# Conditioned gated-recurrence block followed by a top-2 routed expert feed-forward layer

A Trainium2 kernel in raw Bass, and a series of changes to it. Each change is traced through the code, then its result is given.

The first phase conditions four batches of 512 tokens with exponential weighted sums, runs a gated recurrence, picks two of eight experts per token and scatters the rows into `slots`, which has 640 places per expert. The second phase, `experts`, loops over the eight experts. Weight chunks alternate between two halves of `raw1` and `raw2`, ScalarE and VectorE split weights and activations into high and low parts, and TensorE accumulates the output in `ps_y`. ScalarE and VectorE scale the token tiles of `ps_y` into `y`, and GpSimd adds them to the output rows by indirect DMA. Each engine runs its own program for both phases, and counting semaphores alone order the engines; an expert with at most 512 rows takes a narrow body and any other a wide one.

## The inputs

The reference program's inputs, by name, type and shape:

~~~text
x: float32 [4, 512, 512]
fside_BxSxS_0: float32 [4, 512, 512]
cond_512: float32 [4, 128]
L0_cond_w: float32 [512]
L0_cond_u: float32 [512]
L0_attn_W_in: float32 [512, 512]
L0_attn_b_in: float32 [512]
L0_attn_W_decay: float32 [512, 512]
L0_attn_b_decay: float32 [512]
L0_attn_W_gate: float32 [512, 512]
L0_attn_b_gate: float32 [512]
L0_attn_W_out: float32 [512, 512]
L0_attn_b_out: float32 [512]
L0_attn_decay_bias: float32 [512]
L0_cond2_w: float32 [512]
L0_cond2_u: float32 [512]
L0_ffn_Wg: float32 [512, 8]
L0_ffn_w1: float32 [8, 512, 2048]
L0_ffn_w2: float32 [8, 2048, 512]
~~~

## The kernel

This version passes the check below. Parts that the changes do not touch are left out, as marked.

~~~python
from contextlib import ExitStack
import math
import concourse.bass as bass
from concourse import mybir
F32 = mybir.dt.float32
F32R = mybir.dt.float32r
BF16 = mybir.dt.bfloat16
I32 = mybir.dt.int32
U32 = mybir.dt.uint32
ALU = mybir.AluOpType
ACT = mybir.ActivationFunctionType
AX = mybir.AxisListType
P = 128
B, T, C = 4, 512, 512
CT = C // P
TT = T // P
NE, DFF, TOPK = 8, 2048, 2
CAP = math.ceil(1.25 * B * T * TOPK / NE)
ST = CAP // P
ROW = C + NE + 1
NO_TOKEN = 1 << 20
CAPV, DEN_MIN = 30.0, 1e-8
MD2_MIN = 1e-10
FT = DFF // P
FC = 4
NC = FT // FC
W1C, W2C, U1C, U2C, BIN, BGATE, BOUT, BDEC, DBIAS = range(9)
GATE_TILES = [(m, e) for m in range(3) for e in range(CT)]
IN_PSUM = 4
Z_COPIES = len(GATE_TILES) - IN_PSUM
UNITS = [(c, b, p) for c, b in ((0, 0), (0, 1), (1, 0), (0, 2), (1, 1), (0, 3), (1, 2), (1, 3)) for p in range(2)]
RATIO_BUFFER = {(0, 0): 0, (0, 1): 1, (1, 0): 0, (0, 2): 0, (1, 1): 1, (0, 3): 1, (1, 2): 0, (1, 3): 0}
def unit_no(c, b, p):
    return UNITS.index((c, b, p))
class Steps:
    def __init__(self, eng, sem, base):
        self.eng, self.sem, self.base, self.n = eng, sem, base, 0
    def mark(self, ins):
        ins.then_inc(self.sem, 1)
        self.n += 1
    def wait(self):
        self.eng.wait_ge(self.sem, self.base + self.n)
    def do(self, ins):
        self.mark(ins)
        self.wait()
def build_program(nc, x, fside, cond, w1c, u1c, W_in, b_in, W_decay, b_decay, W_gate, b_gate,
                  W_out, b_out, decay_bias, w2c, u2c, Wg, w1, w2, out):
    slots = nc.dram_tensor("slots", ((NE + 1) * CAP, ROW), F32, kind="Internal").ap()
    out_rows = out.rearrange("b t c -> (b t) c")
    with ExitStack() as ctx:
        def sb(name, shape, dt=F32):
            return ctx.enter_context(nc.sbuf_tensor(name, shape, dt))
# ... lines 53 to 55 left out
        with ExitStack() as early:
            cond_buffers = [early.enter_context(nc.sbuf_tensor(name, [P, 2, CT, T], F32)) for name in ("kT", "ek", "ekv")]
# ... lines 58 to 60 left out
        load_sems = [ctx.enter_context(nc.semaphore(name)) for name in (
            "weights_in", "rows_in", "w1_high", "w1_low", "w2_high", "w2_low",
            *(f"first_rows_in_{i}" for i in range(ST - 1)))]
        count_sem = ctx.enter_context(nc.semaphore("count_done"))
# ... lines 65 to 72 left out
        def _(sp):
            first["sync"](sp)
            second["sync"](sp)
        @block.gpsimd
        def _(pool):
            first["gpsimd"](pool)
            second["gpsimd"](pool)
        @block.tensor
        def _(pe):
            first["tensor"](pe)
            second["tensor"](pe)
        @block.scalar
        def _(act):
            first["scalar"](act)
            second["scalar"](act)
        @block.vector
        def _(dve):
            first["vector"](dve)
            second["vector"](dve)
def load_chunk(sp, sem, raw1, raw2, w1, w2, e, c):
    hidden = slice(c * FC * P, (c + 1) * FC * P)
    sp.dma_start(raw1, w1[bass.ds(e, 1), :, hidden].rearrange("o (t p) f -> p (o t) f", p=P)).then_inc(sem, 16)
    sp.dma_start(raw2, w2[bass.ds(e, 1), hidden, :].rearrange("o (t p) n -> p (o t) n", p=P)).then_inc(sem, 16)
def first_pieces(place0):
    raw1, raw2, w1h, w1l, w2h, w2l = place0
    return ([(raw1[:, 0, :, n * P:(n + 1) * P], w1h[:, n], w1l[:, n], 0) for n in range(2)] +
            [(raw2[:, 0, 0], w2h[:, 0], w2l[:, 0], 1)])
def conditioning_and_routing(nc, ctx, phase, ident, counts, s_count, rows, cond_buffers, place0, load_sems,
# ... lines 101 to 103 left out
    def sb(name, shape, dt=F32):
        return phase.enter_context(nc.sbuf_tensor(name, shape, dt))
    def ps(name, shape, dt=F32):
        return phase.enter_context(nc.psum_tensor(name, shape, dt))
    def sem(name):
        return ctx.enter_context(nc.semaphore(name))
# ... lines 110 to 198 left out
    N_V = 9
    N_VEC = N_V + 1
    ROUTE_STEPS = 15 + 2 * TT
    REC_STEPS = 1 + CT
    vec_cond = z_gate[:, 0, :]
    vec_rows = z_gate[0:N_V * CT, 1, 0:P]
    def col(b, c, ct):
        at = b * (2 * CT) + c * CT + ct
        return slice(at, at + 1)
    def sync_program(sp):
        def load_f(b):
            sp.dma_start(f_rows[:], fside[b].rearrange("(i p) c -> p i c", p=P)).then_inc(s_f_in, 16)
        def load_x(b):
            sp.dma_start(x_rows, x[b].rearrange("(i p) c -> p i c", p=P)).then_inc(s_x_in, 16)
        def store(b):
            sp.wait_ge(s_ev_x2, TT * (b + 1))
            sp.dma_start(out_rows[b * T:(b + 1) * T].rearrange("(i p) c -> p i c", p=P), x_rows).then_inc(s_x2_out, 16)
        def load_w(n):
            sp.dma_start(wm[:, n], (W_in, W_decay, W_gate, W_out)[n].rearrange("(t p) n -> p t n", p=P)).then_inc(s_w, 16)
        def clear_slots(first, last):
            for e in range(first, last):
                sp.dma_start(slots[e * CAP:(e + 1) * CAP, :].rearrange("(p i) c -> p i c", i=ST),
                             r2_rows[:, 0:1, :].to_broadcast([P, ST, ROW])).then_inc(s_init, 16)
        for h in range(2):
            half = slice(h * C // 2, (h + 1) * C // 2)
            sp.dma_start(f_rows[:, :, half], fside[0].rearrange("(i p) c -> p i c", p=P)[:, :, half]).then_inc(s_f_in if h else s_f_half, 16)
        sp.wait_ge(s_vec, 16 * N_VEC)
        load_x(0)
        sp.wait_ge(s_f_tp, CT)
        load_f(1)
        for n in range(4):
            load_w(n)
        sp.dma_start(wg[:], Wg.rearrange("(t p) e -> p t e", p=P)).then_inc(s_w, 16)
        sp.wait_ge(s_x_tp, CT)
        load_x(1)
# ... lines 234 to 237 left out
        sp.wait_ge(s_f_tp, 3 * CT)
        load_f(3)
        store(0)
        sp.wait_ge(s_x2_out, 16)
        load_x(2)
        store(1)
        sp.wait_ge(s_x2_out, 32)
        load_x(3)
        sp.wait_ge(s_bwd, 2 * (unit_no(1, B - 2, 1) + 1))
        sp.wait_ge(s_eukv, unit_no(1, B - 2, 1) + 1)
        load_chunk(sp, load_sems[0], place0[0][:, 0], place0[1][:, 0], w1, w2, 0, 0)
        store(2)
        sp.wait_ge(s_bwd, 2 * len(UNITS))
        sp.wait_ge(s_eukv, len(UNITS))
        sp.wait_ge(load_sems[0], 32)
        load_chunk(sp, load_sems[0], place0[0][:, 1], place0[1][:, 1], w1, w2, 0, 1)
        store(3)
        sp.wait_ge(s_x2_out, 16 * B)
        sp.wait_ge(s_disp, 16 * (1 + TT * TOPK * B))
        for i in range(ST):
            sp.dma_start(rows[:, i], slots[i * P:(i + 1) * P]).then_inc(load_sems[6 + i] if i < ST - 1 else load_sems[1], 16)
        sp.wait_ge(s_init, 16 * NE)
    def gpsimd_program(pool):
        g = nc.gpsimd
        setup = Steps(pool, s_pool_setup, 0)
        setup.mark(g.memset(zeros[:], 0.0))
        setup.mark(g.memset(ident[:], 0.0))
        setup.mark(g.memset(lower[:], 1.0))
        setup.do(g.memset(ones[:], 1.0))
        setup.mark(g.affine_select(out=ident[:], in_=ident[:], compare_op=ALU.not_equal, fill=1.0, base=0,
                                   pattern=[[-1, P]], channel_multiplier=1))
# ... lines 269 to 272 left out
        setup.mark(g.iota(token_no[:], [[P, B * TT]], base=0, channel_multiplier=1))
        g.memset(carry[:], 0.0).then_inc(s_consts, 1)
        def ek_products(b, p):
            pool.wait_ge(s_ek, 2 * b + p + 1)
            g.tensor_tensor(ekv[:, b % 2, 2 * p], ek[:, b % 2, 2 * p], kT[:, b % 2, 2 * p], ALU.mult)
            g.tensor_tensor(ekv[:, b % 2, 2 * p + 1], ek[:, b % 2, 2 * p + 1], kT[:, b % 2, 2 * p + 1],
                            ALU.mult).then_inc(s_ekv, 1)
        def products(u):
            c, b, p = UNITS[u]
            pool.wait_ge(s_euk, u + 1)
            g.tensor_tensor(eukv[:, p, 0], euk[:, p, 0], kT[:, b % 2, 2 * p], ALU.mult)
            g.tensor_tensor(eukv[:, p, 1], euk[:, p, 1], kT[:, b % 2, 2 * p + 1], ALU.mult).then_inc(s_eukv, 1)
        def own_add(u):
            r = u % 2
            pool.wait_ge(s_num, 2 * u + 2)
            pool.wait_ge(s_eukv, u + 1)
            pool.dma_start(sums[r][:, :, 0], eukv[:, r], accum_op=ALU.add).then_inc(s_own[r], 16)
        def newton(u):
# ... lines 291 to 297 left out
            last.then_inc(s_newton, 1)
        def dispatch(b, first, last):
            pool.wait_ge(s_dest, b + 1)
            pool.wait_ge(s_init, 16 * NE)
            pool.wait_ge(s_disp, 16)
            for i in range(first, last):
                pool.wait_ge(s_ev_r2, TT * b + i + 1)
                for k in range(TOPK):
                    pool.indirect_dma_start(
# ... lines 307 to 311 left out
        pool.dma_start(slots[0:CAP, :].rearrange("(p i) c -> p i c", i=ST),
                       r2_rows[:, 0:1, :].to_broadcast([P, ST, ROW])).then_inc(s_disp, 16)
        products(0)
        ek_products(0, 1)
# ... lines 316 to 378 left out
    def tensor_program(pe):
        pe.wait_ge(s_pool_setup, 8)
        def vec_turn():
            pe.wait_ge(s_vec, 16 * N_VEC)
            nc.tensor.transpose(ps_small[:, 0:N_V * CT], vec_rows, ident[0:N_V * CT, 0:N_V * CT]).then_inc(s_vt, 1)
        def transpose_f(b, ct):
            if ct == 0:
                pe.wait_ge(s_f_in if b else s_f_half, 16 * (b + 1))
            if b == 0 and ct == CT // 2:
                pe.wait_ge(s_f_in, 16)
# ... lines 389 to 440 left out
        def x2_row(b, i):
            if i == 0:
                pe.wait_ge(s_x2, CT * (b + 1))
                if b >= 1:
                    pe.wait_ge(s_ev_r2, TT * b)
            elif b < B - 1:
                pe.wait_ge(s_ev_x2, TT * b + i)
            elif i >= 2:
                pe.wait_ge(s_ev_x2, TT * b + i - 1)
            for ct in range(CT):
                last = nc.tensor.transpose(x2_bank(b, i)[:, ct * P:(ct + 1) * P], xT[:, b % 2, ct, i * P:(i + 1) * P], ident[:])
            last.then_inc(s_to_x2, 1)
        def r2_row(b, i):
            if i == 0:
                pe.wait_ge(s_r2, b + 1)
                pe.wait_ge(s_ev_x2, TT * (b + 1))
            else:
                pe.wait_ge(s_ev_r2, TT * b + i)
            for ct in range(CT):
                last = nc.tensor.transpose(r2_bank(b, i)[:, ct * P:(ct + 1) * P], sig[:, ct, i * P:(i + 1) * P], ident[:])
            last.then_inc(s_to_r2, 1)
# ... lines 462 to 470 left out
        def logits_tile(ct):
            if ct == 0:
                pe.wait_ge(s_num, 2 * len(UNITS))
            pe.wait_ge(s_r2, B + ct)
            if ct == 0:
# ... lines 476 to 481 left out
        def r2_tile(ct):
            if ct == 0:
                pe.wait_ge(s_x2, CT * (B - 1) + 2)
                pe.wait_ge(s_ev_x2, TT * (B - 1))
                pe.wait_ge(s_ev_r2, TT * (B - 1))
                pe.wait_ge(s_k, CT * B)
            pe.wait_ge(s_r2, B + ct)
            for i in range(TT):
                last = nc.tensor.transpose(r2_bank(B - 1, i)[:, ct * P:(ct + 1) * P], sig[:, ct, i * P:(i + 1) * P], ident[:])
                if ct == CT - 1:
                    last.then_inc(s_to_r2, 1)
        def logits(b):
            pe.wait_ge(s_r2, b + 1)
            if b >= 1:
                pe.wait_ge(s_dest, b)
            for i in range(TT):
                for ct in range(CT):
# ... lines 499 to 501 left out
        def places(b):
            pe.wait_ge(s_sel, b + 1)
            for i in range(TT):
                nc.tensor.matmul(ps_pos[:, i, :], lower[:], sel[:, i, :], start=True, stop=False)
                for j in range(i):
                    nc.tensor.matmul(ps_pos[:, i, :], ones[:], sel[:, j, :], start=False, stop=False)
                last = nc.tensor.matmul(ps_pos[:, i, :], ones[:], carry[:], start=False, stop=True)
            last.then_inc(s_pos, 1)
# ... lines 510 to 527 left out
        pe.wait_ge(s_consts, 2)
        pe.wait_ge(s_w, 16 * 5)
        gate_begin(0)
        gate_begin(1)
# ... lines 532 to 629 left out
        project_tile(2)
        r2_row(2, 3)
        project_tile(3)
        logits_tile(0)
        logits_tile(1)
        logits_tile(2)
        logits_tile(3)
        r2_tile(0)
        r2_tile(1)
        places(3)
        r2_tile(2)
        r2_tile(3)
        pe.wait_ge(s_dest, B)
        nc.tensor.matmul(ps_count, ones[:], carry[:], start=True, stop=True).then_inc(s_count, 1)
        x2_row(3, 0)
        x2_row(3, 1)
        x2_row(3, 2)
        x2_row(3, 3)
        pe.wait_ge(s_ev_r2, TT * B)
    def scalar_program(act):
        a = nc.scalar
        def f_tile(b, ct):
            act.wait_ge(s_f_tp, CT * b + ct + 1)
            if b >= 2 and ct % 2 == 0:
                act.wait_ge(s_bwd, 2 * (unit_no(1, b - 2, ct // 2) + 1))
                act.wait_ge(s_eukv, unit_no(1, b - 2, ct // 2) + 1)
            a.activation(ek[:, b % 2, ct], ps_f[:], ACT.Relu, scale=-1.0, bias=cap_k[:])
            a.activation(kT[:, b % 2, ct], ps_f[:], ACT.Copy).then_inc(s_k, 1)
        def ek_exp(b, p):
            act.wait_ge(s_k, CT * b + 2 * p + 2)
            pair = ek[:, b % 2, 2 * p:2 * p + 2]
            a.activation(pair, pair, ACT.Exp, scale=-1.0, bias=cap_k[:]).then_inc(s_ek, 1)
        def own(u):
            c, b, p = UNITS[u]
# ... lines 664 to 674 left out
        def first_sums(u):
            c, b, p = UNITS[u]
            for i in range(2):
                act.wait_ge(s_bwd, 2 * u + i + 1)
                a.activation(sums[p][:, i, :, 0], sums[p][:, i, :, 0], ACT.Copy,
                             scale=inv_md2[:, col(b, c, 2 * p + i)]).then_inc(s_first, 1)
        def first_reciprocal(u):
            r = u % 2
            act.wait_ge(s_den, u + 1)
            act.wait_ge(s_eukv, u + 1)
            a.activation(euk[:, r], sums[r][:, :, 1], ACT.Ln).then_inc(s_ln, 1)
            act.wait_ge(s_ln, u + 1)
            a.activation(euk[:, r], euk[:, r], ACT.Exp, scale=-1.0).then_inc(s_rec, 1)
        def copy_x(b, ct):
            act.wait_ge(s_x_tp, CT * b + ct + 1)
            if b >= 2 and ct == 0:
                act.wait_ge(s_sig2, b - 1)
            a.activation(xT[:, b % 2, ct], ps_x[:], ACT.Copy).then_inc(s_xT, 1)
        def gate_source(k):
            m, e = GATE_TILES[k]
            return (z_in, z_dec, z_gate)[m], (vec[:, BIN, e:e + 1], bdec[:, e:e + 1], vec[:, BGATE, e:e + 1])[m], e
        def gate_sum(b, k):
            if k == 0 and b >= 1:
                act.wait_ge(s_wo, CT * b)
            z, bias, e = gate_source(k)
            act.wait_ge(s_mm, 12 * b + k + 1)
            a.activation(z[:, e], ps_mm[:, k % 3, :], ACT.Identity, bias=bias).then_inc(s_z, 1)
        def gate_inputs(b):
            act.wait_ge(s_z, Z_COPIES * b + CT)
            a.activation(z_in[:], z_in[:], ACT.Silu)
            act.wait_ge(s_z, Z_COPIES * (b + 1))
            a.activation(z_dec[:], z_dec[:], ACT.Sigmoid).then_inc(s_dec, 1)
        def gate_sigmoid(b, k):
            z, bias, e = gate_source(k)
            act.wait_ge(s_mm, 12 * b + k + 1)
            a.activation(z[:, e], ps_mm[:, k % 3, :], ACT.Sigmoid, bias=bias).then_inc(s_gates, 1)
# ... lines 711 to 718 left out
        def sigmoid_x2(b):
            act.wait_ge(s_x2, CT * (b + 1))
            act.wait_ge(s_r1, b + 2)
            a.activation(sig[:], xT[:, b % 2], ACT.Sigmoid).then_inc(s_sig2, 1)
# ... lines 723 to 729 left out
        def exponentials():
            act.preload_act_table_set("natural_log_exp_and_others")
        def x2_row(b, i):
            if i == 0:
                act.wait_ge(s_x_tp, CT * min(b + 2, B))
                act.wait_ge(s_x2_out, 16 * b)
            act.wait_ge(s_to_x2, TT * b + i + 1)
            a.activation(x_rows[:, i], x2_bank(b, i), ACT.Copy).then_inc(s_ev_x2, 1)
        def r2_row(b, i):
            if i == 0:
                act.wait_ge(s_init, 16 * NE)
                act.wait_ge(s_disp, 16 * (1 + TT * TOPK * min(b, B - 2)))
            act.wait_ge(s_to_r2, TT * b + i + 1)
            a.activation(rows_of(b)[:, i, 0:C], r2_bank(b, i), ACT.Copy).then_inc(s_ev_r2, 1)
        def probabilities(b):
            act.wait_ge(s_shift, b + 1)
            a.activation(pe_[:], pe_[:], ACT.Exp).then_inc(s_pexp, 1)
        setup = Steps(act, s_setup_a, 0)
        def ew_exp():
            act.wait_ge(s_setup_v, 3)
            setup.do(a.activation(ew[:], vec[:, W1C:W2C + 1, :], ACT.Exp))
            setup.do(a.activation(ew[:], ew[:], ACT.Exp, scale=-1.0))
        def tf_exp():
            act.wait_ge(s_setup_v, 6)
            setup.do(a.activation(tf[:], tf[:], ACT.Exp, scale=-1.0))
        def ownb():
            act.wait_ge(s_setup_v, SETUP_MD2)
            setup.do(a.activation(own_bias[:, 0:B * 2 * CT], one_md2[:], ACT.Ln))
            a.activation(own_bias[:], own_bias[:], ACT.Identity, scale=-1.0, bias=cap_k[:]).then_inc(s_consts, 1)
        act.preload_act_table_set("natural_log_exp_and_others")
        act.dma_start(vec_cond[:], cond.rearrange("b d -> (b d)").partition_broadcast(P)).then_inc(s_vec, 16)
# ... lines 761 to 956 left out
        exponentials()
        act.wait_ge(load_sems[0], 32)
        act.wait_ge(s_bwd, 2 * len(UNITS))
        for raw, high, _, which in first_pieces(place0):
            a.activation(high, raw, ACT.Copy).then_inc(load_sems[2 + 2 * which], 1)
        probabilities(3)
        r2_row(3, 0)
# ... lines 964 to 970 left out
    def vector_program(dve):
# ... lines 972 to 1003 left out
        dve.wait_ge(s_template, 1)
        v.memset(r2_rows[:, 0, C + NE:ROW].bitcast(U32), NO_TOKEN).then_inc(s_template, 1)
        def backward(u):
            c, b, p = UNITS[u]
# ... lines 1008 to 1011 left out
            for i in range(2):
                ct = 2 * p + i
                v.tensor_tensor_scan(sums[p][:, i, 1, ::-1], d0(b, c, ct, T), ek[:, b % 2, ct, ::-1], 0.0, ALU.mult, ALU.add)
                v.tensor_tensor_scan(sums[p][:, i, 0, ::-1], d0(b, c, ct, T), ekv[:, b % 2, ct, ::-1], 0.0,
                                     ALU.mult, ALU.add).then_inc(s_bwd, 1)
        def fold(u):
            c, b, p = UNITS[u]
# ... lines 1019 to 1044 left out
        def first_half():
            dve.wait_ge(s_sig1, 1)
            dve.wait_ge(s_ratio, unit_no(0, 0, 0) + 1)
            v.scalar_tensor_tensor(out=ratio_of(0, 0)[:, 0:2], in0=ratio_of(0, 0)[:, 0:2], scalar=neg_scale[:, 0:1],
                                   in1=sig[:, 0:2], op0=ALU.mult, op1=ALU.mult).then_inc(s_r1_half, 1)
        def first_out(b):
            dve.wait_ge(s_sig1, b + 1)
            dve.wait_ge(s_ratio, unit_no(0, b, 1) + 1)
            part = slice(2 if b == 0 else 0, CT)
            v.scalar_tensor_tensor(out=ratio_of(0, b)[:, part], in0=ratio_of(0, b)[:, part], scalar=neg_scale[:, b:b + 1],
                                   in1=sig[:, part], op0=ALU.mult, op1=ALU.mult).then_inc(s_r1, 1)
        def decay_inputs(b):
            dve.wait_ge(s_dec, b + 1)
            v.scalar_tensor_tensor(out=z_in[:], in0=z_dec[:], scalar=1.0, in1=z_in[:],
                                   op0=ALU.subtract, op1=ALU.mult).then_inc(s_rec_steps, 1)
        def states(b):
            dve.wait_ge(s_rec_steps, REC_STEPS * b + 1)
            for e in range(CT):
                v.tensor_tensor_scan(z_in[:, e], z_dec[:, e], z_in[:, e], 0.0, ALU.mult, ALU.subtract).then_inc(s_rec_steps, 1)
        def products_y(b):
            for e in range(CT):
                dve.wait_ge(s_rec_steps, REC_STEPS * b + 2 + e)
                dve.wait_ge(s_gates, CT * b + e + 1)
                v.tensor_tensor(z_gate[:, e], z_gate[:, e], z_in[:, e], ALU.mult).then_inc(s_y, 1)
        def residual(b):
            for e in range(CT):
                dve.wait_ge(s_wo, CT * b + e + 1)
                v.scalar_tensor_tensor(out=xT[:, b % 2, e], in0=bank(e), scalar=vec[:, BOUT, e:e + 1],
                                       in1=xT[:, b % 2, e], op0=ALU.add, op1=ALU.add).then_inc(s_x2, 1)
        def second_out(b):
            dve.wait_ge(s_sig2, b + 1)
            dve.wait_ge(s_ratio, unit_no(1, b, 1) + 1)
            v.scalar_tensor_tensor(out=sig[:], in0=ratio_of(1, b), scalar=neg_scale[:, b:b + 1], in1=sig[:],
                                   op0=ALU.mult, op1=ALU.mult).then_inc(s_r2, 1)
        def residual_tile(e):
            b = B - 1
            dve.wait_ge(s_wo, CT * b + e + 1)
            v.scalar_tensor_tensor(out=xT[:, b % 2, e], in0=bank(e), scalar=vec[:, BOUT, e:e + 1],
                                   in1=xT[:, b % 2, e], op0=ALU.add, op1=ALU.add).then_inc(s_x2, 1)
        def second_out_tile(ct):
            b = B - 1
            dve.wait_ge(s_sig2, B + ct)
            dve.wait_ge(s_ratio, unit_no(1, b, ct // 2) + 1)
            v.scalar_tensor_tensor(out=sig[:, ct], in0=ratio_of(1, b)[:, ct], scalar=neg_scale[:, b:b + 1], in1=sig[:, ct],
                                   op0=ALU.mult, op1=ALU.mult).then_inc(s_r2, 1)
# ... lines 1090 to 1108 left out
        def place(b, st):
            dve.wait_ge(s_init, 16 * NE)
            dve.wait_ge(s_disp, 16 * (1 + TT * TOPK * min(b, B - 2)))
            if b == B - 1:
                dve.wait_ge(s_mm, len(GATE_TILES) * B)
            st.mark(v.tensor_copy(rows_of(b)[:, :, C + NE:ROW].bitcast(U32),
                                  token_no[:, b * TT:(b + 1) * TT].rearrange("p (i o) -> p i o", o=1)))
# ... lines 1116 to 1126 left out
            st.do(v.tensor_reduce(dest_f[:], slot_t[:], AX.X, ALU.add))
            v.tensor_tensor(dest[:, b % 2], dest_f[:], top_f[:], ALU.add).then_inc(s_dest, 1)
            assert st.n == ROUTE_STEPS, st.n
        dve.wait_ge(s_pool_setup, 8)
# ... lines 1131 to 1234 left out
        select(3, routing[3])
        def first_low(n):
            raw, high, low, which = first_pieces(place0)[n]
            dve.wait_ge(load_sems[2 + 2 * which], n + 1 if which == 0 else 1)
            v.tensor_tensor(low, raw, high.bitcast(F32), ALU.subtract).then_inc(load_sems[3 + 2 * which], 1)
        first_low(0)
        place(3, routing[3])
        dve.wait_ge(s_count, 1)
        v.tensor_scalar(counts[:], ps_count, 1.0, float(CAP), ALU.max, ALU.min).then_inc(s_count, 1)
        dve.wait_ge(s_count, 2)
        first_low(1)
        first_low(2)
        dve.wait_ge(s_ev_r2, TT * B)
    return {"sync": sync_program, "gpsimd": gpsimd_program, "tensor": tensor_program,
            "scalar": scalar_program, "vector": vector_program}
def experts(nc, ctx, ident, counts, rows, s_count, place0, load_sems, slots, out_rows, w1, w2):
    def sb(name, shape, dt=F32):
        return ctx.enter_context(nc.sbuf_tensor(name, shape, dt))
    def ps(name, shape, dt=F32):
        return ctx.enter_context(nc.psum_tensor(name, shape, dt))
    def sem(name):
        return ctx.enter_context(nc.semaphore(name))
    raw1, raw2, w1h, w1l, w2h, w2l = place0
    xh, xl = sb("xh", [P, CT, CAP], F32R), sb("xl", [P, CT, CAP], F32R)
    next_xh, next_xl = sb("next_xh", [P, CT, CAP], F32R), sb("next_xl", [P, CT, CAP], F32R)
    hh, hl = sb("hh", [P, 2, CAP], F32R), sb("hl", [P, 2, CAP], F32R)
    y = sb("y", [P, ST, C])
    gate, next_gate = sb("gate", [P, ST]), sb("next_gate", [P, ST])
    token, next_token = sb("token", [P, ST], U32), sb("next_token", [P, ST], U32)
    ps_h = ps("ps_h", [P, 2, 512])
    ps_t = ps("ps_t", [P, CT, P])
    ps_y = ps("ps_y", [P, ST, C])
    s_w, s_rows, s_wh1, s_wl1, s_wh2, s_wl2 = load_sems[:6]
    s_first_rows = load_sems[6:]
    s_next, s_next_gate, s_next_token = sem("next_rows_in"), sem("next_gate_ready"), sem("next_token_ready")
    s_tp, s_xh, s_xl = sem("rows_transposed2"), sem("x_high"), sem("x_low")
    s_h, s_hh, s_hl, s_f = sem("hidden_done"), sem("hidden_high"), sem("hidden_low"), sem("hidden_used")
    s_cur_h, s_cur_l = sem("x_high_current"), sem("x_low_current")
    s_ya, s_yv = sem("y_even"), sem("y_odd")
    s_gate, s_token, s_add = sem("gate_ready"), sem("token_ready"), sem("rows_added")
    s_y0, s_h0 = sem("y_cleared"), sem("hidden_cleared")
    s_out = {i: sem(f"output_tile_{i}_done") for i in (4, 3, 2, 0)}
    WIDE = 512
    HALF = CAP // 2
    WIDTHS = range(2 * P, CAP + 1, P // 4)
    TURN_FROM = 2
    EVEN_ORDER, ODD_ORDER = (4, 2, 0), (3, 1)
    Y_EVEN, Y_ODD = len(EVEN_ORDER), len(ODD_ORDER)
    def weights(sp, e, c, parity):
        load_chunk(sp, s_w, raw1[:, parity], raw2[:, parity], w1, w2, e, c)
    def first_turned(i):
        return ps_y[:, i, :].rearrange("p (t q) -> p t q", q=P)
    def hidden_part(wide, j, k):
        return (k, k * HALF, (k + 1) * HALF) if wide else (j, 0, WIDE)
    def sync_program(sp):
        def chunk(e, c):
            sp.wait_ge(s_wl2, 16 * e + (4 * c + 4))
            sp.nop(nofuse=True)
            sp.wait_ge(s_w, 128 * e + 32 * (c + 2))
            sp.nop(nofuse=True)
            weights(sp, e + (c + 2) // NC, (c + 2) % NC, c % 2)
        def next_rows(e):
            sp.wait_ge(s_tp, ST * (e + 1))
            sp.nop(nofuse=True)
            sp.wait_ge(s_next_gate, e + 1)
            sp.nop(nofuse=True)
            sp.wait_ge(s_next_token, e + 1)
            sp.nop(nofuse=True)
            sp.dma_start(rows[:], slots[bass.ds(e * CAP + CAP, CAP)].rearrange("(i p) c -> p i c", p=P)).then_inc(s_next, 16)
        def expert(e, last):
            if not last:
                next_rows(e)
            for c in range(NC - 2 if last else NC):
                chunk(e, c)
        expert(0, False)
        with sp.Fori(1, NE - 1) as e:
            expert(e, False)
        expert(NE - 1, True)
        sp.wait_ge(s_w, 32 * NE * NC)
        sp.sem_inc(s_w, 32)
        sp.wait_ge(s_next, 16 * (NE - 1))
    def gpsimd_program(pool):
        g = nc.gpsimd
        for s in s_first_rows:
            pool.wait_ge(s, 16)
        pool.wait_ge(s_rows, 16)
        g.tensor_copy(next_token[:], rows[:, :, C + NE:ROW].bitcast(U32).rearrange("p i o -> p (i o)")).then_inc(s_next_token, 1)
        pool.wait_ge(s_wl1, 2)
        pool.wait_ge(s_wl2, 1)
        g.memset(y[:], 0.0).then_inc(s_y0, 1)
        def expert(e, first, last=False):
            pool.wait_ge(s_next_token, e + 1)
            if not first:
                pool.wait_ge(s_add, 16 * ST * e)
            pool.nop(nofuse=True)
            g.tensor_copy(token[:], next_token[:]).then_inc(s_token, 1)
            pool.wait_ge(s_token, e + 1)
            if not last:
                pool.wait_ge(s_next, 16 * (e + 1))
                pool.nop(nofuse=True)
                g.tensor_copy(next_token[:], rows[:, :, C + NE:ROW].bitcast(U32).rearrange("p i o -> p (i o)")).then_inc(s_next_token, 1)
            pool.wait_ge(s_y0, 1)
            for i in (*range(ST - 1, 1, -1), 0, 1):
                if i % 2 == 0:
                    pool.wait_ge(s_ya, Y_EVEN * (e + 1) + EVEN_ORDER.index(i) + 1)
                else:
                    pool.wait_ge(s_yv, Y_ODD * (e + 1) + ODD_ORDER.index(i) + 1)
                pool.nop(nofuse=True)
                pool.indirect_dma_start(
                    out=out_rows, out_offset=bass.IndirectOffsetOnAxis(ap=token[:, i:i + 1], axis=0),
                    in_=y[:, i, :], in_offset=None, bounds_check=B * T - 1, oob_is_err=False,
                    compute_op=ALU.add).then_inc(s_add, 16)
        expert(0, True)
        with pool.Fori(1, NE - 1) as e:
            expert(e, False)
        expert(NE - 1, False, True)
        pool.wait_ge(s_add, 16 * ST * NE)
    def tensor_program(pe):
        def first_turn(i):
            pe.wait_ge(s_first_rows[i] if i < ST - 1 else s_rows, 16)
            for ct in range(CT):
                last = nc.tensor.transpose(first_turned(i)[:, ct, :], rows[:, i, ct * P:(ct + 1) * P], ident[:])
            last.then_inc(s_tp, 1)
        def turn(e, i):
            pe.wait_ge(s_next, 16 * (e + 1))
            pe.wait_ge(s_xl, ST * (e + 1) + i)
            for ct in range(CT):
                last = nc.tensor.transpose(ps_t[:, ct, :], rows[:, i, ct * P:(ct + 1) * P], ident[:])
            last.then_inc(s_tp, 1)
        def turn_one_of(e, q, first, last):
            if last == first + 1:
                if first < ST:
# ... lines 1367 to 1375 left out
        def up(hidden, j, count):
            def products(n):
                wide = n > WIDE
                for k in range(2 if wide else 1):
# ... lines 1380 to 1386 left out
                    for dt in range(CT):
                        nc.tensor.matmul(o, w1h[:, j, dt, :], xh[:, dt, lo:hi], start=(dt == 0), stop=False)
                        nc.tensor.matmul(o, w1h[:, j, dt, :], xl[:, dt, lo:hi], start=False, stop=False)
                        last = nc.tensor.matmul(o, w1l[:, j, dt, :], xh[:, dt, lo:hi], start=False, stop=(dt == CT - 1))
                    last.then_inc(s_h, 1 if wide else 2)
            def choose(widths):
                if len(widths) == 1:
# ... lines 1394 to 1398 left out
                with pe.Else():
                    choose(widths[middle + 1:])
            pe.wait_ge(s_wl1, hidden + 1)
            choose(WIDTHS)
        def down(hidden, j, count, first=False, last=False):
            def slot_tile(i):
                tok = slice(i * P, (i + 1) * P)
                nc.tensor.matmul(ps_y[:, i, :], hh[:, j, tok], w2h[:, j], start=first, stop=False)
                nc.tensor.matmul(ps_y[:, i, :], hl[:, j, tok], w2h[:, j], start=False, stop=False)
                return nc.tensor.matmul(ps_y[:, i, :], hh[:, j, tok], w2l[:, j], start=False, stop=last)
            pe.wait_ge(s_wl2, hidden + 1)
            pe.wait_ge(s_hl, 2 * hidden + 4)
            for i in range(ST - 1, 1, -1):
                with pe.If(count > i * P):
                    done = slot_tile(i)
                    if last:
                        done.then_inc(s_out[i], 1)
                if first:
                    with pe.Else():
                        pe.sem_inc(s_out[i], 1)
            done = slot_tile(0)
            if last:
                done.then_inc(s_out[0], 1)
            slot_tile(1).then_inc(s_f, 1)
        pe.sem_inc(s_f, 2)
        pe.wait_ge(s_count, 2)
        pe.wait_ge(s_wl1, 2)
        pe.wait_ge(s_wl2, 1)
        for n in range(38):
            nc.tensor.matmul(ps_t[:].rearrange("p t q -> p (t q)"), w1h[:, 0, n % CT], w2h[:, 0], start=True, stop=True)
        for i in range(ST):
            first_turn(i)
        with pe.Fori(0, NE) as e:
            count = pe.value_load(counts[0:1, bass.ds(e, 1)], min_val=1, max_val=CAP)
            pe.wait_ge(s_cur_h, e + 1)
            pe.wait_ge(s_cur_l, e + 1)
            pe.wait_ge(s_hl, 2 * FT * e + 2)
            pe.nop(nofuse=True)
            with pe.Fori(0, FT // 2) as q:
                at = e * FT + q * 2
                up(at, 0, count)
# ... lines 1440 to 1442 left out
                with pe.If(q < 1):
                    pe.wait_ge(s_ya, Y_EVEN * (e + 1))
                    pe.wait_ge(s_yv, Y_ODD * (e + 1))
                    down(at, 0, count, first=True)
                with pe.Else():
# ... lines 1448 to 1454 left out
    def by_width(eng, e, body):
        count = eng.value_load(counts[0:1, bass.ds(e, 1)], min_val=1, max_val=CAP)
        with eng.If(count < WIDE + 1):
            body(False)
        with eng.Else():
            body(True)
    def tile_no(i):
        return nc.s_assert_within(i, 0, ST - 1, skip_runtime_bounds_check_because=(
            "the branch around it is taken from the first tile's turn on"))
    def turned_before(j):
        return {0: (-(1 + TURN_FROM // 2) - 1, 2), 2: (-TURN_FROM, 1)}.get(j)
    def scalar_program(act):
        a = nc.scalar
        def token_high(e, i):
            act.wait_ge(s_tp, ST * (e + 1) + i + 1)
            a.activation(next_xh[:, :, bass.ds(i * P, P)], ps_t[:], ACT.Copy).then_inc(s_xh, 1)
        def split(e, c, j):
            hidden = e * FT + c * FC + j
            if j == 2:
                act.wait_ge(s_w, 128 * e + 32 * c + 64)
            a.activation(w1h[:, j % 2], raw1[:, bass.ds((c + j // 2) % 2, 1), :, (j + 2) % FC * P:((j + 2) % FC + 1) * P]
                         .rearrange("p o t q -> p (o t) q"), ACT.Copy).then_inc(s_wh1, 1)
            act.wait_ge(s_f, hidden + 2)
            a.activation(w2h[:, (j + 1) % 2], raw2[:, bass.ds((c + (j + 1) // FC) % 2, 1), (j + 1) % FC]
                         .rearrange("p o n -> p (o n)"), ACT.Copy).then_inc(s_wh2, 1)
        act.sem_inc(s_ya, Y_EVEN)
        act.wait_ge(s_count, 2)
        for i in range(ST):
            act.wait_ge(s_tp, i + 1)
            a.activation(xh[:, :, i * P:(i + 1) * P], first_turned(i), ACT.Copy).then_inc(s_xh, 1)
        act.sem_inc(s_cur_h, 1)
        with act.Fori(0, NE) as e:
            def body(wide):
                with act.Fori(0, NC) as c:
                    for j in range(FC):
                        hidden = e * FT + c * FC + j
                        if turned_before(j):
                            more, start = turned_before(j)
                            with act.If(c > start - 1):
                                with act.If(e < NE - 1):
                                    token_high(e, tile_no(c * 2 + more))
                        act.wait_ge(s_f, hidden + 1)
                        for k in range(2 if wide else 1):
                            bank, lo, hi = hidden_part(wide, j % 2, k)
                            act.wait_ge(s_h, 2 * hidden + (k + 1 if wide else 2))
                            a.activation(hh[:, j % 2, lo:hi], ps_h[:, bank, 0:hi - lo], ACT.Relu).then_inc(s_hh, 1 if wide else 2)
                        if j == FC - 1:
                            with act.If(c > NC - 2):
                                if not wide:
                                    act.wait_ge(s_token, e + 1)
                                    act.sem_inc(s_ya, 1)
                                with act.If(e < NE - 1):
                                    act.wait_ge(s_xh, ST * (e + 2))
                                    a.activation(xh[:], next_xh[:], ACT.Copy).then_inc(s_cur_h, 1)
                                    split(e, c, j)
                            with act.Else():
                                split(e, c, j)
                        else:
                            split(e, c, j)
                act.wait_ge(s_gate, e + 1)
                act.wait_ge(s_y0, 1)
                act.wait_ge(s_token, e + 1)
                for i in EVEN_ORDER if wide else EVEN_ORDER[1:]:
                    act.wait_ge(s_out[i], e + 1)
                    a.activation(y[:, i], ps_y[:, i, :], ACT.Copy, scale=gate[:, i:i + 1]).then_inc(s_ya, 1)
            by_width(act, e, body)
    def vector_program(dve):
        v = nc.vector
        def token_low(e, i):
            dve.wait_ge(s_xh, ST * (e + 1) + i + 1)
            v.tensor_tensor(next_xl[:, :, bass.ds(i * P, P)], ps_t[:],
                            next_xh[:, :, bass.ds(i * P, P)].bitcast(F32), ALU.subtract).then_inc(s_xl, 1)
        def split(e, c, j):
            hidden = e * FT + c * FC + j
            dve.wait_ge(s_wh1, hidden + 3)
            v.tensor_tensor(w1l[:, j % 2], raw1[:, bass.ds((c + j // 2) % 2, 1), :, (j + 2) % FC * P:((j + 2) % FC + 1) * P]
                            .rearrange("p o t q -> p (o t) q"), w1h[:, j % 2].bitcast(F32), ALU.subtract).then_inc(s_wl1, 1)
# ... lines 1532 to 1546 left out
        dve.wait_ge(s_rows, 16)
        v.tensor_copy(next_gate[:], rows[:, :, C:C + 1].rearrange("p i o -> p (i o)")).then_inc(s_next_gate, 1)
        with dve.Fori(0, NE) as e:
            dve.wait_ge(s_next_gate, e + 1)
            dve.wait_ge(s_ya, Y_EVEN * (e + 1))
            dve.wait_ge(s_yv, Y_ODD * (e + 1))
            v.tensor_copy(gate[:], next_gate[:]).then_inc(s_gate, 1)
            dve.wait_ge(s_gate, e + 1)
            def body(wide):
                with dve.Fori(0, NC) as c:
                    for j in range(FC):
                        hidden = e * FT + c * FC + j
                        if turned_before(j):
                            more, start = turned_before(j)
                            with dve.If(c > start - 1):
                                with dve.If(e < NE - 1):
                                    token_low(e, tile_no(c * 2 + more))
                        for k in range(2 if wide else 1):
                            bank, lo, hi = hidden_part(wide, j % 2, k)
                            dve.wait_ge(s_hh, 2 * hidden + (k + 1 if wide else 2))
                            v.scalar_tensor_tensor(out=hl[:, j % 2, lo:hi], in0=ps_h[:, bank, 0:hi - lo], scalar=0.0,
                                                   in1=hh[:, j % 2, lo:hi].bitcast(F32), op0=ALU.max,
                                                   op1=ALU.subtract).then_inc(s_hl, 1 if wide else 2)
                        if j == FC - 1:
                            with dve.If(c > NC - 2):
                                with dve.If(e < NE - 1):
                                    dve.wait_ge(s_xl, ST * (e + 2))
                                    v.tensor_copy(xl[:], next_xl[:]).then_inc(s_cur_l, 1)
                                    dve.wait_ge(s_next, 16 * (e + 1))
                                    dve.wait_ge(s_gate, e + 1)
                                    v.tensor_copy(next_gate[:], rows[:, :, bass.ds(e + (C + 1), 1)].rearrange("p i o -> p (i o)")).then_inc(s_next_gate, 1)
                                    split(e, c, j)
                            with dve.Else():
                                split(e, c, j)
                        else:
                            split(e, c, j)
                dve.wait_ge(s_y0, 1)
                dve.wait_ge(s_token, e + 1)
                for i in ODD_ORDER:
                    if i == 1:
                        dve.wait_ge(s_f, e * FT + (FT + 2))
                    else:
                        dve.wait_ge(s_out[i], e + 1)
                    v.tensor_scalar(y[:, i], ps_y[:, i, :], gate[:, i:i + 1], None, ALU.mult).then_inc(s_yv, 1)
            by_width(dve, e, body)
    return {"sync": sync_program, "gpsimd": gpsimd_program, "tensor": tensor_program,
            "scalar": scalar_program, "vector": vector_program}
_INS = ["x", "fside_BxSxS_0", "cond_512", "L0_cond_w", "L0_cond_u", "L0_attn_W_in", "L0_attn_b_in",
        "L0_attn_W_decay", "L0_attn_b_decay", "L0_attn_W_gate", "L0_attn_b_gate", "L0_attn_W_out",
        "L0_attn_b_out", "L0_attn_decay_bias", "L0_cond2_w", "L0_cond2_u", "L0_ffn_Wg", "L0_ffn_w1", "L0_ffn_w2"]
def kernel(**inputs):
# ... lines 1598 to 1603 left out
    for name in _INS:
        a = _np.ascontiguousarray(inputs[name])
        arrays[f"in_{name}_dram"] = a
        args.append(nc.dram_tensor(f"in_{name}_dram", a.shape, _mybir.dt.from_np(a.dtype), kind="ExternalInput").ap())
    args.append(nc.dram_tensor("out_0_dram", (B, T, C), _mybir.dt.float32, kind="ExternalOutput").ap())
# ... lines 1609 to 1612 left out
~~~

## The check

Each version is built for the chip and then run in the instruction-level simulator with its race detector on. The run must end, and the outputs must be finite and agree with the reference within bounds. A version can fail by a data race (a PSUM bank conflict among them), a semaphore race, a deadlock, NaN or inf, wrong values, a read of memory that it has not written, or a refusal by the build. The simulator fills memory that was never written with NaN and refuses most reads of bytes that still belong to an earlier tile.

## Change 1, to the kernel above

This one passes the check and is taken as given; later changes start from it.

~~~diff
--- before.py
+++ after.py
@@ -247,10 +247,6 @@
         sp.wait_ge(s_eukv, unit_no(1, B - 2, 1) + 1)
         load_chunk(sp, load_sems[0], place0[0][:, 0], place0[1][:, 0], w1, w2, 0, 0)
         store(2)
-        sp.wait_ge(s_bwd, 2 * len(UNITS))
-        sp.wait_ge(s_eukv, len(UNITS))
-        sp.wait_ge(load_sems[0], 32)
-        load_chunk(sp, load_sems[0], place0[0][:, 1], place0[1][:, 1], w1, w2, 0, 1)
         store(3)
         sp.wait_ge(s_x2_out, 16 * B)
         sp.wait_ge(s_disp, 16 * (1 + TT * TOPK * B))
@@ -645,7 +641,6 @@
         x2_row(3, 1)
         x2_row(3, 2)
         x2_row(3, 3)
-        pe.wait_ge(s_ev_r2, TT * B)
     def scalar_program(act):
         a = nc.scalar
         def f_tile(b, ct):
@@ -1306,6 +1301,8 @@
                 next_rows(e)
             for c in range(NC - 2 if last else NC):
                 chunk(e, c)
+        sp.wait_ge(s_w, 32)
+        weights(sp, 0, 1, 1)
         expert(0, False)
         with sp.Fori(1, NE - 1) as e:
             expert(e, False)
~~~

## Change 2, on top of change 1

~~~diff
--- before.py
+++ after.py
@@ -641,6 +641,7 @@
         x2_row(3, 1)
         x2_row(3, 2)
         x2_row(3, 3)
+        pe.wait_ge(s_ev_r2, TT * B)
     def scalar_program(act):
         a = nc.scalar
         def f_tile(b, ct):
@@ -1482,6 +1483,8 @@
         act.sem_inc(s_cur_h, 1)
         with act.Fori(0, NE) as e:
             def body(wide):
+                if not wide:
+                    act.sem_inc(s_ya, 1)
                 with act.Fori(0, NC) as c:
                     for j in range(FC):
                         hidden = e * FT + c * FC + j
~~~

The change puts back the tensor engine's closing wait on `s_ev_r2` and adds a `sem_inc` of `s_ya` at the start of ScalarE's narrow `body`, beside the later one. Two things are to be checked: whether `s_ya` rises by exactly `Y_EVEN` per expert in both widths, and whether each wait on `s_ya` passes only after the copies into `y` that it stands for.

`act.sem_inc(s_ya, Y_EVEN)` starts the count at 3. A wide body adds 3, one for each copy of tiles 4, 2 and 0. A narrow body now adds 1 at its head, 1 after `act.wait_ge(s_token, e + 1)` and 2 for `EVEN_ORDER[1:]`, which is 4 against `Y_EVEN` = 3. The 4096 picks average 512 per expert, so at least one expert is narrow, and each leaves the count one too high for all later waits.

That surplus exists only once the second `sem_inc` has run; the one at the head comes earlier. Take the first narrow expert e behind a wide expert e - 1. The wide copies lift `s_ya` from 3e to 3e + 3, and GpSimd's add of that expert's tile 4 waits for 3e + 1. No wait stands between those copies and the new `sem_inc`. The Trainium skill's PSUM page states that semaphore operations run on the sequencer, which waits for dispatch of earlier instructions and not for completion. The increment can therefore make 3e + 1 itself, and the add reads `y[:, 4]` before its copy.

Verdict: it fails with a semaphore race.

Result: the version failed with a semaphore race.

~~~text
SemaphoreRace: Activation (I-3250) increments semaphore 182:y_even from 12 to 13 and is not ordered after Pool (I-688)'s wait for it >= 10, which can be met by Activation (I-3701) (incremented it to 10) and also by this update: on hardware the wait may pass after either.
~~~

## Change 3, on top of change 1

~~~diff
--- before.py
+++ after.py
@@ -641,6 +641,7 @@
         x2_row(3, 1)
         x2_row(3, 2)
         x2_row(3, 3)
+        pe.wait_ge(s_ev_r2, TT * B)
     def scalar_program(act):
         a = nc.scalar
         def f_tile(b, ct):
@@ -1482,6 +1483,8 @@
         act.sem_inc(s_cur_h, 1)
         with act.Fori(0, NE) as e:
             def body(wide):
+                if not wide:
+                    act.sem_inc(s_ya, 1)
                 with act.Fori(0, NC) as c:
                     for j in range(FC):
                         hidden = e * FT + c * FC + j
@@ -1497,9 +1500,6 @@
                             a.activation(hh[:, j % 2, lo:hi], ps_h[:, bank, 0:hi - lo], ACT.Relu).then_inc(s_hh, 1 if wide else 2)
                         if j == FC - 1:
                             with act.If(c > NC - 2):
-                                if not wide:
-                                    act.wait_ge(s_token, e + 1)
-                                    act.sem_inc(s_ya, 1)
                                 with act.If(e < NE - 1):
                                     act.wait_ge(s_xh, ST * (e + 2))
                                     a.activation(xh[:], next_xh[:], ACT.Copy).then_inc(s_cur_h, 1)
~~~

The change restores the tensor engine's closing wait on `s_ev_r2` and moves the narrow `sem_inc` of `s_ya` to the start of `body`, without its wait on `s_token`. Two things are to be checked: whether the previous expert's increments of `s_ya` have all landed before the bare `sem_inc`, and whether GpSimd's add of tile 4 may safely start once that count is reached.

A narrow body adds 1 and two copies, a wide body three copies, so each expert still adds 3. In the version it starts from, the `sem_inc` stood behind `act.wait_ge(s_token, e + 1)`. GpSimd raises `s_token` only after `s_add` reaches 16 * ST * e, so after all its `s_ya` waits for expert e - 1. Now no wait stands between the previous expert's copies and it. By the Trainium skill's PSUM page, semaphore operations run on the sequencer, which waits for dispatch and not completion. The previous expert's copies can still be in flight.

A narrow expert's own tile 4 is harmless: with at most 512 rows, its places keep `NO_TOKEN`, above the bounds check of 2047. The count does not belong to that expert alone, however. Let expert e - 1 be wide. Its copies lift `s_ya` from 3e, and GpSimd's add of its tile 4 waits for 3e + 1. The bare increment of narrow expert e can supply that value first, and the add then reads `y[:, 4]` before ScalarE has written it.

Verdict: it fails with a semaphore race.

Result: the version failed with a semaphore race.

~~~text
SemaphoreRace: Activation (I-3250) increments semaphore 182:y_even from 12 to 13 and is not ordered after Pool (I-688)'s wait for it >= 10, which can be met by Activation (I-3697) (incremented it to 10) and also by this update: on hardware the wait may pass after either.
~~~

## Change 4, on top of change 1

~~~diff
--- before.py
+++ after.py
@@ -641,6 +641,7 @@
         x2_row(3, 1)
         x2_row(3, 2)
         x2_row(3, 3)
+        pe.wait_ge(s_ev_r2, TT * B)
     def scalar_program(act):
         a = nc.scalar
         def f_tile(b, ct):
@@ -1309,7 +1310,7 @@
         expert(NE - 1, True)
         sp.wait_ge(s_w, 32 * NE * NC)
         sp.sem_inc(s_w, 32)
-        sp.wait_ge(s_next, 16 * (NE - 1))
+        sp.wait_ge(s_next, 16 * NE)
     def gpsimd_program(pool):
         g = nc.gpsimd
         for s in s_first_rows:
@@ -1319,32 +1320,30 @@
         pool.wait_ge(s_wl1, 2)
         pool.wait_ge(s_wl2, 1)
         g.memset(y[:], 0.0).then_inc(s_y0, 1)
-        def expert(e, first, last=False):
+        def expert(e, first):
             pool.wait_ge(s_next_token, e + 1)
             if not first:
                 pool.wait_ge(s_add, 16 * ST * e)
             pool.nop(nofuse=True)
             g.tensor_copy(token[:], next_token[:]).then_inc(s_token, 1)
             pool.wait_ge(s_token, e + 1)
-            if not last:
-                pool.wait_ge(s_next, 16 * (e + 1))
-                pool.nop(nofuse=True)
-                g.tensor_copy(next_token[:], rows[:, :, C + NE:ROW].bitcast(U32).rearrange("p i o -> p (i o)")).then_inc(s_next_token, 1)
+            pool.wait_ge(s_next, 16 * (e + 1))
+            pool.nop(nofuse=True)
+            g.tensor_copy(next_token[:], rows[:, :, C + NE:ROW].bitcast(U32).rearrange("p i o -> p (i o)")).then_inc(s_next_token, 1)
             pool.wait_ge(s_y0, 1)
-            for i in (*range(ST - 1, 1, -1), 0, 1):
+            for i in range(ST):
                 if i % 2 == 0:
-                    pool.wait_ge(s_ya, Y_EVEN * (e + 1) + EVEN_ORDER.index(i) + 1)
+                    pool.wait_ge(s_ya, Y_EVEN * (e + 1) + i // 2 + 1)
                 else:
-                    pool.wait_ge(s_yv, Y_ODD * (e + 1) + ODD_ORDER.index(i) + 1)
+                    pool.wait_ge(s_yv, Y_ODD * (e + 1) + i // 2 + 1)
                 pool.nop(nofuse=True)
                 pool.indirect_dma_start(
                     out=out_rows, out_offset=bass.IndirectOffsetOnAxis(ap=token[:, i:i + 1], axis=0),
                     in_=y[:, i, :], in_offset=None, bounds_check=B * T - 1, oob_is_err=False,
                     compute_op=ALU.add).then_inc(s_add, 16)
         expert(0, True)
-        with pool.Fori(1, NE - 1) as e:
+        with pool.Fori(1, NE) as e:
             expert(e, False)
-        expert(NE - 1, False, True)
         pool.wait_ge(s_add, 16 * ST * NE)
     def tensor_program(pe):
         def first_turn(i):
~~~

The change restores the tensor engine's closing wait on `s_ev_r2`, gives GpSimd's last expert the same body as the others, raises sync's final `s_next` target, and adds tiles in ascending order. Two things are to be checked: whether `s_next` reaches every value waited for, and whether the `i // 2 + 1` thresholds on `s_ya` and `s_yv` match the order in which `y` is written.

`next_rows(e)` is the only DMA that raises `s_next`, by 16, and sync calls it when `not last`: experts 0 to 6, so the total is 112. GpSimd's body for expert 7 now waits for 16 * 8 = 128, and sync's last line waits for 128 too. Neither can pass. That fault is reached only at expert 7; the second place breaks at expert 0.

`s_ya` starts at 3. For expert 0 and i = 0 the wait is 3 + 0 + 1 = 4. ScalarE writes in `EVEN_ORDER`, tiles 4, 2, 0, so in a wide body the value 4 comes from tile 4's copy, and in a narrow body from the `sem_inc` after `s_token`. Either way GpSimd's first `indirect_dma_start` in `experts` reads `y[:, 0]` while ScalarE has still to write it. That copy waits for `s_gate`, `s_y0`, `s_token` and `s_out[0]`, none of which follows this DMA; no wait on `s_add` stands there. The write into `y[:, 0]` races the DMA's read. Tile 1 is mismatched likewise, since `ODD_ORDER` writes 3 first.

Verdict: it fails with a data race.

Result: the version failed with a data race.

~~~text
RaceCondition: Single-core race (core 0)
WRITE(y) without proper synchronization with prior op READ(y) that updates rows_added to 16, but this WRITE only waited on rows_added >= 0. The prior op is SDMA packets on SWDGE queue 0 (qPoolDynamic) engines 0,1,2,3,4,5,6,7,8,9,10,11,12,13,14,15 (#49 on engine 0).
Prior Instruction I-642 :  PL DMACopy out=[dt.float32@out_0_dram_set:[[512, 2048], [1, 512]]] in=[dt.float32@y_set:[[2560, 128], [1, 512]], dt.uint32@token_set:[[5, 128], [1, 1]], R[Pool_val_2047_640]] queue=qPoolDynamic mode=Copy oob_is_err=False cce_op=AluOpType.add single_packet=False ant_dge_precooked=False  update:S[rows_added]+=16
[cut]
~~~
